# A change to a kernel

A Trainium2 kernel in raw Bass. Each change is traced through the code before it is run; then its result is given, and at the end why.

## The inputs

From the reference program:

~~~python
kernel_name = 'mk_adaln_d2_jaxref_r4_4a64d1'
~~~

The reference program's inputs, by name, type and shape:

~~~text
L0_attn_x: float32 [4, 2048, 256]
L0_attn_W_qk: float32 [512, 256]
L0_attn_b_qk: float32 [512]
L0_attn_lepe_w: float32 [256, 1, 3]
L0_attn_lepe_b: float32 [256]
L0_ffn_Win: float32 [256, 64]
L0_ffn_bin_: float32 [64]
L0_ffn_W1: float32 [64, 16]
L0_ffn_b1: float32 [64, 16]
L0_ffn_W2: float32 [64, 16]
L0_ffn_b2: float32 [64]
L0_ffn_Wout: float32 [64, 256]
L0_ffn_bout: float32 [256]
L0_c: float32 [4, 256]
L0_wmod: float32 [256, 1536]
L1_attn_Wq: float32 [256, 256]
L1_attn_Wk: float32 [256, 256]
L1_attn_Wv: float32 [256, 256]
L1_attn_Wp: float32 [256, 256]
L1_attn_bp: float32 [256]
L1_ffn_w_gate: float32 [704, 256]
L1_ffn_w_up: float32 [704, 256]
L1_ffn_w_down: float32 [256, 704]
L1_c: float32 [4, 256]
L1_wmod: float32 [256, 1536]
~~~

## The kernel

This version passes the check below. Parts that the changes do not touch are left out, as marked.

~~~python
from contextlib import ExitStack, contextmanager
import numpy as np
import concourse.bass as bass
from concourse import mybir
F32 = mybir.dt.float32
BF16 = mybir.dt.bfloat16
ALU = mybir.AluOpType
ACT = mybir.ActivationFunctionType
AX_X = mybir.AxisListType.X
P = 128
B, N, D = 4, 2048, 256
C = D // P
TB = N // P
T = B * TB
GT = 4
GN = GT * P
# ... lines 17 to 21 left out
FI = 704
FC = -(-FI // P)
QB = 16
LN_EPS = 1e-5
MAGIC = 4194304.0
SUB_ONE = 1.0 + 2.0 ** -21
SA, CA, GA, SB_, CB, GB_ = range(6)
class Tiles:
    def __init__(self, sem):
        self.sem = sem
    def start(self, eng):
        eng.sem_inc(self.sem, 2)
    def done(self, ins):
        ins.then_inc(self.sem, 1)
    def ready(self, eng, g):
        eng.wait_ge(self.sem, g + 3)
    def before(self, eng, g, n):
        eng.wait_ge(self.sem, g + 3 - n)
class Held:
    def __init__(self, eng, sem):
        self.eng, self.sem = eng, sem
    def __call__(self):
        self.eng.sem_inc(self.sem, 1)
class Order:
    def __init__(self, eng, sem):
        self.eng, self.sem, self.base, self.n = eng, sem, 0, 0
    def __call__(self, ins):
        ins.then_inc(self.sem, 1)
        self.n += 1
        self.eng.wait_ge(self.sem, self.base + self.n)
    @contextmanager
    def loop(self, count, steps):
        base, n = self.base, self.n
        with self.eng.Fori(0, count) as i:
            self.base, self.n = base + (i * steps + n), 0
            yield i
            assert self.n == steps, (self.n, steps)
        self.base, self.n = base, n + count * steps
def pipelined(order, count, stages, unroll=2):
    lags = [lag for lag, _ in stages]
    head = unroll * (-(-(max(lags) + 1) // unroll))
    steps = [0] * len(stages)
    def step(s, python_s):
        for k, (lag, f) in enumerate(stages):
            if python_s is None or lag <= python_s < count + lag:
                before = order.n
                f(s - lag, (step.parity - lag) % unroll)
                steps[k] = order.n - before
    for s in range(head):
        step.parity = s
        step(s, s)
    trips = (count - head) // unroll
    if trips > 0:
        with order.loop(trips, unroll * sum(steps)) as i:
            for u in range(unroll):
                step.parity = u
                step(i * unroll + (head + u), None)
# ... lines 79 to 84 stand in the diff
        f(k, 1)
class Core:
    def __init__(self, nc, ctx, dram):
        self.nc, self.ctx, self.dram = nc, ctx, dram
        self.x = self.sb("x", [P, T, D])
        self.mod = self.sb("mod", [P, B, 6, D])
        self.gateT = self.sb("gateT", [P, C, B])
        self.ident = self.sb("ident", [P, P])
        self.ones3 = self.sb("ones3", [3, GN], BF16)
        self.part = self.sb("part", [3, 2])
# ... lines 95 to 100 stand in the diff
    def sem(self, name):
        return self.ctx.enter_context(self.nc.semaphore(name))
    def tiles(self, name):
        return Tiles(self.sem(name))
def split3(order, core, src, out, hi, rest):
    dve = order.eng
    order(dve.tensor_copy(hi, src))
    order(dve.scalar_tensor_tensor(rest, hi, core.part[:, 0:1], src, ALU.mult, ALU.add))
# ... lines 109 to 115 stand in the diff
            ins = dve.bn_stats(st[:, b * TB + t, :], core.x[:, b * TB + t, :])
            ins.then_inc(order.sem, 1)
            order.n += 1
    dve.wait_ge(order.sem, order.base + order.n)
    order(dve.tensor_tensor(core.mean[:, :], st[:, :, 1], st[:, :, 4], ALU.add))
    order(dve.tensor_tensor(core.rstd[:, :], st[:, :, 1], st[:, :, 4], ALU.subtract))
    order(dve.tensor_scalar(core.mean[:, :], core.mean[:, :], 0.5, None, ALU.mult))
    order(dve.tensor_tensor(core.rstd[:, :], core.rstd[:, :], core.rstd[:, :], ALU.mult))
    order(dve.tensor_tensor(st[:, :, 0], st[:, :, 2], st[:, :, 5], ALU.add))
    order(dve.tensor_scalar(core.rstd[:, :], core.rstd[:, :], 0.25, LN_EPS, ALU.mult, ALU.add))
    dve.scalar_tensor_tensor(st[:, :, 1], st[:, :, 0], 1.0 / D, core.rstd[:, :], ALU.mult, ALU.add
# ... lines 127 to 132 stand in the diff
def modulation(core, layer, cT, wmod):
    nc, L = core.nc, f"m{layer}_"
    with ExitStack() as ctx:
        c_sb = core.sb(L + "c", [P, C, B], ctx=ctx)
        s_sb = core.sb(L + "s", [P, C, B], ctx=ctx)
        c_all = core.sb(L + "c_all", [P, C, B, P], ctx=ctx)
        ones = core.sb(L + "ones", [P, P], ctx=ctx)
        w_sb = core.sb(L + "w", [P, C, 6 * D], ctx=ctx)
        sign = core.sb(L + "sign", [P, B, 2, D], ctx=ctx)
        sT = core.sb(L + "sT", [P, C, B], ctx=ctx)
        loaded, silu, spread, rows, copied, o_sem = (
            core.sem(L + n) for n in ("loaded", "silu", "spread", "rows", "copied", "order"))
        CW = 3 * D // 2
        block = ctx.enter_context(nc.Block())
        @block.sync
        def _(sp):
            sp.dma_start(c_sb[:, :, :], cT.rearrange("(k p) b -> p k b", p=P)).then_inc(loaded, 16)
            sp.dma_start(w_sb[:, :, :], wmod.rearrange("(k p) n -> p k n", p=P)).then_inc(loaded, 16)
            if layer == 0:
                sp.dma_start(core.ident[:, :], core.dram["ident"]).then_inc(loaded, 16)
                sp.dma_start(core.part[:, :], core.dram["part"]).then_inc(loaded, 16)
                for b in range(B):
                    sp.dma_start(core.x[:, b * TB:(b + 1) * TB, :], core.dram["L0_attn_x"][b].rearrange(
                        "(t p) d -> p t d", p=P)).then_inc(loaded, 16)
        @block.scalar
        def _(act):
            act.wait_ge(loaded, 128 if layer == 0 else 32)
            act.activation(s_sb[:, :, :], c_sb[:, :, :], ACT.Silu).then_inc(silu, 1)
        @block.tensor
        def _(pe):
# ... lines 163 to 181 left out
        def _(dve):
            order = Order(dve, o_sem)
# ... lines 184 to 186 left out
            dve.wait_ge(silu, 1)
# ... lines 188 to 213 left out
def modulated(order, core, b, t, scale, out, done):
    dve = order.eng
    g = b * TB + t
    order(dve.tensor_scalar(out, core.x[:, g, :], core.mean[:, bass.ds(g, 1)], core.rstd[:, bass.ds(g, 1)],
                            ALU.subtract, ALU.mult))
    done(dve.tensor_tensor(out, out, core.mod[:, b, scale, :], ALU.mult))
def attention0(core):
    nc, d = core.nc, core.dram
    with ExitStack() as ctx:
        sb = lambda name, shape, dt=F32: core.sb("a0_" + name, shape, dt, ctx)
        sem = lambda name: core.sem("a0_" + name)
        tiles = lambda name: core.tiles("a0_" + name)
# ... lines 226 to 235 left out
        norm = sb("norm", [P, 2, D])
        h = sb("h", [P, 2, C, P + 1])
        hT = sb("hT", [P, 2, C, P])
# ... lines 239 to 251 left out
        loaded, var_ready, std_ready, o_sem, o_act, bias_ready, sums_ready, rot1_done, rot1_copied, rot2_done, mix_ready, taps_ready = (
            sem(n) for n in ("loaded", "var_ready", "std_ready", "order", "act_order", "bias_ready", "sums_ready",
                             "rot1_done", "rot1_copied", "rot2_done", "mix_ready", "taps_ready"))
        h_scaled, h_ready, h_turned, hT_ready, hTb_ready, k_summed, k_exp, k_ready, kv_added = (
            tiles(n) for n in ("h_scaled", "h_ready", "h_turned", "hT_ready", "hTb_ready", "k_summed", "k_exp", "k_ready",
                               "kv_added"))
        q_summed, q_exp, q_ready, pe_ready, out_summed, x_ready = (
            tiles(n) for n in ("q_summed", "q_exp", "q_ready", "pe_ready", "out_summed", "x_ready"))
        ps = core.ps
# ... lines 261 to 269 left out
        def _(sp):
            sp.dma_start(w[:, :, :], d["W_qkT"].rearrange("(k p) n -> p k n", p=P)).then_inc(loaded, 16)
            sp.dma_start(rot[:, :, :, :], d["rot"]).then_inc(loaded, 16)
            sp.dma_start(block_mask[:, :], d["block_mask"]).then_inc(loaded, 16)
            sp.dma_start(head_mask[:, :], d["head_mask"]).then_inc(loaded, 16)
            for c in range(C):
                rows = slice(c * P, (c + 1) * P)
                sp.dma_start(lepe[:, c, 0:3], d["L0_attn_lepe_w"][rows].rearrange("p o n -> p (o n)")).then_inc(loaded, 16)
                sp.dma_start(lepe[:, c, 3:4], d["L0_attn_lepe_b"][rows].rearrange("(p a) -> p a", a=1)).then_inc(loaded, 16)
            sp.dma_start(b_row[:, :], d["L0_attn_b_qk"].rearrange("(a n) -> a n", a=1).broadcast_to([3, 2 * D])
                         ).then_inc(loaded, 16)
        @block.vector
        def _(dve):
            order = Order(dve, o_sem)
# ... lines 284 to 288 left out
            dve.wait_ge(loaded, 16 * LOADS)
# ... lines 290 to 294 left out
            def batch(b):
# ... lines 296 to 331 left out
                def residual(q, p):
                    for j in range(GT):
                        g, s = b * TB + q * GT + j, j % 2
                        out_summed.ready(dve, g)
                        order(dve.tensor_scalar(z[:, s, :, :], out_ps[s][:, :, P:P + HC], 1e-6, None, ALU.add))
                        order(dve.reciprocal(z[:, s, :, :], z[:, s, :, :]))
                        order(dve.tensor_tensor(
                            att[:, s, :].rearrange("p (c h e) -> p c h e", c=C, h=HC),
                            out_ps[s][:, :, 0:P].rearrange("p c (h e) -> p c h e", h=HC),
                            z[:, s, :, :].unsqueeze(3).to_broadcast([P, C, HC, HD]), ALU.mult))
                        order(dve.tensor_tensor(att[:, s, :], pe_ps[s], att[:, s, :], ALU.add))
                        x_ready.done(dve.tensor_tensor(core.x[:, g, :], core.x[:, g, :], att[:, s, :], ALU.add))
# ... lines 344 to 349 left out
        def _(pool):
            held = Held(pool, core.sem("a0_pool_turns"))
            for s in (h_ready, hTb_ready):
                s.start(pool)
            def batch(b):
                def shifted(t, p):
                    g = b * TB + t
                    h_scaled.ready(pool, g)
                    kv_added.before(pool, g, 2)
                    held()
                    h_ready.done(pool.tensor_tensor(h[:, p, :, 0:P], norm[:, p, :].rearrange("p (c n) -> p c n", c=C),
                                                    core.mod[:, b, SA, :].rearrange("p (c n) -> p c n", c=C), ALU.add))
                def kept(t, p):
                    g = b * TB + t
                    hT_ready.ready(pool, g)
                    held()
                    hTb_ready.done(pool.tensor_copy(hTb[:, :, bass.ds(t * P + 1, P)], hT[:, p, :, :]))
                pool.wait_ge(x_ready.sem, b * TB + 2)
                held()
                pipelined(Order(pool, None), TB, [(0, shifted), (1, kept)])
# ... lines 370 to 372 left out
        def _(act):
# ... lines 374 to 377 left out
            def batch(b):
# ... lines 379 to 406 left out
        def _(pe):
            for s in (h_turned, k_summed, kv_added, q_summed, out_summed):
                s.start(pe)
            pe.wait_ge(loaded, 16 * LOADS)
            pe.wait_ge(bias_ready, 1)
            def batch(b):
# ... lines 413 to 432 left out
                pe.wait_ge(x_ready.sem, b * TB + 2)
# ... lines 434 to 465 left out
def feedforward0(core):
    nc, d = core.nc, core.dram
    with ExitStack() as ctx:
        sb = lambda name, shape, dt=F32: core.sb("f0_" + name, shape, dt, ctx)
        sem = lambda name: core.sem("f0_" + name)
        tiles = lambda name: core.tiles("f0_" + name)
# ... lines 472 to 475 left out
        w_gated = sb("w_gated", [P, B, D])
# ... lines 477 to 479 left out
        norm = sb("norm", [P, 2, D])
        h = sb("h", [P, 2, GT, D])
        hT = sb("hT", [P, 2, C, GN])
        relu = sb("relu", [P, HALF, GN])
        gT = sb("gT", [P, 2, GN])
        loaded, var_ready, std_ready, o_sem, ready = (sem(n) for n in ("loaded", "var_ready", "std_ready", "order", "ready"))
        h_scaled, h_ready, h_turned, hT_ready, s_summed, relu_ready, g_ready, out_summed, x_ready = (
            tiles(n) for n in ("h_scaled", "h_ready", "h_turned", "hT_ready", "s_summed", "relu_ready", "g_ready",
                               "out_summed", "x_ready"))
        ps = core.ps
# ... lines 490 to 492 left out
        def _(sp):
            for half in range(2):
                rows, cols = slice(half * M0, (half + 1) * M0), slice(half * HALF, (half + 1) * HALF)
                sp.dma_start(w_in[:, :, rows], d["L0_ffn_Win"].rearrange("(k p) n -> p k n", p=P)).then_inc(loaded, 16)
                for dst, name in ((w1, "L0_ffn_W1"), (b1, "L0_ffn_b1"), (w2, "L0_ffn_W2")):
                    sp.dma_start(dst[rows, :], d[name][:, cols]).then_inc(loaded, 16)
                sp.dma_start(w_out[rows, :], d["L0_ffn_Wout"]).then_inc(loaded, 16)
            sp.wait_ge(ready, 1)
            sp.dma_start(b2[0:M0, :], d["L0_ffn_b2"].rearrange("(p a) -> p a", a=1)).then_inc(loaded, 16)
            for half in range(2):
                sp.dma_start(bin_row[:, half * M0:(half + 1) * M0],
                             d["L0_ffn_bin_"].rearrange("(a n) -> a n", a=1).broadcast_to([3, M0])).then_inc(loaded, 16)
            sp.dma_start(bo_row[:, :], d["L0_ffn_bout"].rearrange("(a n) -> a n", a=1).broadcast_to([3, D])).then_inc(loaded, 16)
        @block.vector
        def _(dve):
            order = Order(dve, o_sem)
# ... lines 509 to 511 left out
            dve.wait_ge(loaded, 16 * (LOADS + 2))
# ... lines 513 to 519 left out
            def batch(b):
# ... lines 521 to 537 left out
                def residual(q, p):
                    for j in range(GT):
                        g = b * TB + q * GT + j
                        out_summed.ready(dve, g)
                        x_ready.done(dve.tensor_tensor(core.x[:, g, :], ps[:, 4 + j % 2, 0:D], core.x[:, g, :], ALU.add))
# ... lines 543 to 546 left out
        def _(pool):
            held = Held(pool, core.sem("f0_pool_turns"))
            h_ready.start(pool)
            def batch(b):
                def shifted(q, p):
                    for j in range(GT):
                        g = b * TB + q * GT + j
                        h_scaled.ready(pool, g)
                        if j == 0:
                            h_turned.before(pool, b * GB + q, 2)
                        held()
                        h_ready.done(pool.tensor_tensor(h[:, p, j, :], norm[:, j % 2, :], core.mod[:, b, SB_, :], ALU.add))
                pipelined(Order(pool, None), GB, [(0, shifted)])
# ... lines 560 to 562 left out
        def _(act):
# ... lines 564 to 566 left out
            def batch(b):
                def turned(q, p):
                    G = b * GB + q
                    h_turned.ready(act, G)
                    s_summed.before(act, G, 2)
                    hT_ready.done(act.activation(hT[:, p, :, :], ps[:, 0:C, :], ACT.Copy))
                def expand(q, p):
                    G = b * GB + q
                    s_summed.ready(act, G)
                    for j in range(HALF):
                        if j == 0:
                            g_ready.before(act, G, 1)
                        relu_ready.done(act.activation(relu[:, j, :], ps[:, 2 + p, :], ACT.Relu,
                                                       bias=b1[:, j:j + 1], scale=w1[:, j:j + 1]))
                pipelined(Order(act, None), GB, [(0, turned), (1, expand)])
# ... lines 582 to 585 left out
        def _(pe):
# ... lines 587 to 589 left out
            def batch(b):
# ... lines 591 to 613 left out
                pe.wait_ge(x_ready.sem, b * TB + 2)
# ... lines 615 to 617 left out
def attention1(core):
# ... lines 619 to 665 left out
    with ExitStack() as ctx:
        sb = lambda name, shape, dt=F32: core.sb("a1_" + name, shape, dt, ctx)
        sem = lambda name: core.sem("a1_" + name)
        tiles = lambda name: core.tiles("a1_" + name)
# ... lines 670 to 672 left out
        w_gated = sb("w_gated", [P, C, D])
        bp_row, bp3 = sb("bp_row", [3, D]), sb("bp3", [3, B, D], BF16)
        norm = sb("norm", [P, 2, D])
# ... lines 676 to 687 left out
        with ExitStack() as early:
            eb = lambda name, shape, dt=F32: core.sb("a1_" + name, shape, dt, early)
            hT = eb("hT", [P, C, GN])
# ... lines 691 to 696 left out
        loaded, var_ready, std_ready, o_sem, ready, stored, gated = (
            sem(n) for n in ("loaded", "var_ready", "std_ready", "order", "ready", "stored", "gated"))
        h_scaled, h_ready, h_turned, hT_ready, qk_summed, part_hi, part_rest, part_mid, part_lo = (
            tiles(n) for n in ("h_scaled", "h_ready", "h_turned", "hT_ready", "qk_summed", "part_hi", "part_rest",
                               "part_mid", "part_lo"))
# ... lines 702 to 705 left out
        stacked, top_in = sem("stacked"), sem("top_in")
        oT_summed, oT_ready, out_summed, x_ready = (tiles(n) for n in ("oT_summed", "oT_ready", "out_summed", "x_ready"))
        ps = core.ps
# ... lines 709 to 712 left out
        def _(sp):
            for i, name in enumerate(("WqT", "WkT")):
                sp.dma_start(w_qk[:, :, i * D:(i + 1) * D], d[name].rearrange("(k p) n -> p k n", p=P)).then_inc(loaded, 16)
            sp.dma_start(w_v[:, :, :], d["WvT"].rearrange("(k p) n -> p k n", p=P)).then_inc(loaded, 16)
            sp.dma_start(w_p[:, :, :], d["WpT"].rearrange("(k p) n -> p k n", p=P)).then_inc(loaded, 16)
            sp.dma_start(bp_row[:, :], d["L1_attn_bp"].rearrange("(a n) -> a n", a=1).broadcast_to([3, D])).then_inc(loaded, 16)
            sp.wait_ge(ready, 1)
            held = Held(sp, core.sem("a1_queue_turns"))
            with sp.Fori(0, B) as b:
                for G in range(GB):
                    for i in range(2 * C):
# ... lines 724 to 726 left out
                        if n >= 1:
                            sp.wait_ge(stored, b * (16 * GB * 2 * C) + 16 * n)
                        held()
                        sp.dma_start(scratch[i // C, i % C, :, :, G * GN:(G + 1) * GN], parts[:, n % 2, :, :]).then_inc(stored, 16)
                sp.wait_ge(stored, b * (16 * GB * 2 * C) + 16 * GB * 2 * C)
# ... lines 732 to 763 left out
        def _(dve):
            order = Order(dve, o_sem)
# ... lines 766 to 770 left out
            dve.wait_ge(loaded, 16 * (LOADS - 1))
# ... lines 772 to 776 left out
            def batch(b):
                for c in range(C):
                    ins = dve.tensor_tensor(w_gated[:, c, :], w_p[:, c, :], core.mod[:, b, GA, :], ALU.mult)
                    order(ins) if c < C - 1 else ins.then_inc(gated, 1)
# ... lines 781 to 793 left out
                def step(kind, hd, r, index, s, slot):
# ... lines 795 to 825 left out
                def residual(t, p):
                    g = b * TB + t
                    out_summed.ready(dve, g)
                    x_ready.done(dve.tensor_tensor(core.x[:, g, :], ps[:, 2 + p, 0:D], core.x[:, g, :], ALU.add))
# ... lines 830 to 833 left out
        def _(pool):
            held = Held(pool, core.sem("a1_pool_turns"))
            for s in (h_ready, vh_ready):
                s.start(pool)
            def batch(b):
                def shifted(q, p):
                    for j in range(GT):
                        g = b * TB + q * GT + j
                        h_scaled.ready(pool, g)
                        h_turned.before(pool, g, 2)
                        held()
                        h_ready.done(pool.tensor_tensor(h[:, j % 2, :], norm[:, j % 2, :], core.mod[:, b, SA, :], ALU.add))
                def head_v(hd, p):
                    n = b * H + hd
                    if not (isinstance(hd, int) and hd < 2):
                        pv_summed.ready(pool, (n - 1) * TB - 1)
                    held()
                    vh_ready.done(pool.tensor_copy(vh[:, p, :, 0:HD], v_all[:, :, bass.ds(hd * HD, HD)]))
                pipelined(Order(pool, None), GB, [(0, shifted)])
                v_kept.ready(pool, b * TB + TB - 1)
                held()
                pipelined(Order(pool, None), H, [(0, head_v)])
# ... lines 856 to 860 left out
        def _(act):
# ... lines 862 to 864 left out
            def batch(b):
                vh_ready.ready(act, b * H - 1)
                def groups(q, p):
# ... lines 868 to 871 left out
                    for i in range(2 * C):
                        n = G * 2 * C + i
                        qk_summed.ready(act, n)
                        act.wait_ge(stored, (n - 1) * 16) if not (isinstance(q, int) and q == 0 and i < 2) else None
# ... lines 876 to 908 left out
        def _(pe):
            for s in (h_turned, qk_summed, v_summed, step_filled, scores, pv_summed, oT_summed, out_summed):
                s.start(pe)
            pe.wait_ge(loaded, 16 * (LOADS - 1))
            pe.wait_ge(ready, 1)
            def batch(b):
# ... lines 915 to 939 left out
                pe.wait_ge(x_ready.sem, b * TB + 2)
# ... lines 941 to 943 left out
                def step(kind, hd, r, index, s, slot):
# ... lines 945 to 988 left out
                def head(hd, r, first, plan):
                    s = 0
                    for t, now in enumerate(plan):
                        for q in range(GB):
# ... lines 993 to 998 left out
                            elif q < len(now) + (q > 1):
                                kind, offset, index = now[q - (q > 1)]
                                step(kind, hd + offset, r + offset, index, first + s, slot_of(r, s))
                                s += 1
                heads(Order(pe, None), 0, head)
                step("out", H - 1, H - 1, 0, H * STEPS - 1, 1)
                step_read.ready(pe, (b + 1) * (H * STEPS) - 1)
                pe.wait_ge(gated, b + 1)
                def turn(t, p):
                    oT_ready.before(pe, b * TB + t, 2)
                    for c in range(C):
                        ins = pe.transpose(ps[:, p, c * P:(c + 1) * P], o_tok[:, t, c * P:(c + 1) * P], core.ident[:, :])
                    oT_summed.done(ins)
                def outs(t, p):
                    g = b * TB + t
                    oT_ready.ready(pe, g)
                    x_ready.before(pe, g, 2)
                    for c in range(C):
                        pe.matmul(ps[:, 2 + p, 0:D], oT[:, p, c, :], w_gated[:, c, :], start=(c == 0), stop=False)
                    out_summed.done(pe.matmul(ps[:, 2 + p, 0:D], core.ones3[:, 0:P], bp3[:, b, :], start=False, stop=True))
                for t in range(TB):
                    turn(t, t % 2)
                    if t >= 1:
                        outs(t - 1, (t - 1) % 2)
                outs(TB - 1, (TB - 1) % 2)
            with pe.Fori(0, B) as b:
                batch(b)
def fp4_scale(order, x, amax, scale, inv):
    dve = order.eng
    order(dve.tensor_reduce(amax, x.rearrange("p (a e) -> p a e", e=QB), AX_X, ALU.max, apply_absolute_value=True))
    order(dve.tensor_scalar(scale, amax, 1.0 / 6.0, 1e-12, ALU.mult, ALU.max))
    order(dve.reciprocal(inv, scale))
# ... lines 1031 to 1041 stand in the diff
    nc, d = core.nc, core.dram
    with ExitStack() as ctx:
        sb = lambda name, shape, dt=F32: core.sb("f1_" + name, shape, dt, ctx)
# ... lines 1045 to 1080 stand in the diff
        def _(sp):
            for i, (name, r, m, n) in enumerate(W):
                if i:
                    sp.wait_ge(w_normed, i)
                sp.dma_start(w_raw[0:m, 0:n], d[name][r:r + m, :]).then_inc(loaded, 16)
            held = Held(sp, core.sem("f1_queue_turns"))
            with sp.Fori(0, B) as b:
                with sp.Fori(0, TB) as t:
                    x_ready.ready(sp, b * TB + t)
                    held()
                    sp.dma_start(out[b, bass.ds(t * P, P), :], core.x[:, b * TB + t, :]).then_inc(stored, 16)
# ... lines 1092 to 1099 stand in the diff
            for i, (name, r, m, n) in enumerate(W):
                act.wait_ge(w_normed, i + 1)
                act.activation(w_abs[0:m, 0:n], w_t[0:m, 0:n], ACT.Abs, scale=MAGIC).then_inc(w_abs_ready, 1)
                for k in range(0, n, P):
                    act.wait_ge(w_turned, turned + 1)
                    kk = min(P, n - k)
                    if n == D:
                        at = r + (FI if name == "L1_ffn_w_up" else 0)
                        dst = w_gu[:, k // P, at:at + m]
                    else:
# ... lines 1110 to 1153 stand in the diff
                    dve.wait_ge(w_turned, turned)
                fp4_round(order, w_t[0:m, 0:n], w_abs[0:m, 0:n], ht[0:m, 0, 0:n], hq[0:m, 0, 0:n], sc,
                          lambda ins: ins.then_inc(w_quant, 1))
# ... lines 1157 to 1207 stand in the diff
                s.start(pe)
            turned = 0
            for i, (name, r, m, n) in enumerate(W):
                pe.wait_ge(w_quant, i + 1)
                for k in range(0, n, P):
                    kk = min(P, n - k)
                    if turned >= 2:
                        pe.wait_ge(w_kept, turned - 1)
# ... lines 1216 to 1253 stand in the diff
    cos, sin = np.cos(theta), np.sin(theta)
    rot = np.zeros((P, C, 2, P), np.float32)
    for i in range(half):
        c, r = 2 * i // P, 2 * i % P
        m = np.array([[cos[i], -sin[i]], [sin[i], cos[i]]], np.float32)
        rot[r:r + 2, c, 0, r:r + 2] = m
        rot[r:r + 2, c, 1, r:r + 2] = m.T
    block_mask = np.kron(np.eye(HC), np.ones((HD, HD))).astype(np.float32) / N
    head_mask = np.kron(np.eye(HC), np.ones((HD, 1))).astype(np.float32) / N
    part = np.array([[0, 0], [-1, 0], [-1, -1]], np.float32)
    return {"ident": np.eye(P, dtype=np.float32), "rot": rot, "block_mask": block_mask, "head_mask": head_mask, "part": part}
def program(nc, d, out, last=4):
    with ExitStack() as ctx:
        core = Core(nc, ctx, d)
        modulation(core, 0, d["L0_cT"], d["L0_wmod"])
# ... lines 1269 to 1297 left out
~~~

## The check

Each version is built for the chip and then run in the instruction-level simulator with its race detector on. The run must end, and the outputs must be finite and agree with the reference within bounds. A version can fail by a data race, a semaphore race, a deadlock, NaN or inf, wrong values, a read of memory that it has not written, or a refusal by the build. The simulator fills memory that was never written with NaN and refuses most reads of bytes that still belong to an earlier tile.

## Change 1, to the kernel above

~~~diff
--- before.py
+++ after.py
@@ -79,6 +79,27 @@
     for s in range(head + max(trips, 0) * unroll, count + max(lags)):
         step.parity = s
         step(s, s)
+def stream(order, per, stages):
+    counts = [0] * len(stages)
+    def step(b, s):
+        for k, (lag, f) in enumerate(stages):
+            t, at = s - lag, b
+            if t < 0:
+                if isinstance(b, int) and b == 0:
+                    continue
+                t, at = t + per, b - 1
+            if isinstance(at, int) and at == B:
+                continue
+            before = order.n
+            f(at, t)
+            counts[k] = order.n - before
+    for s in range(per):
+        step(0, s)
+    with order.loop(B - 1, per * sum(counts)) as i:
+        for s in range(per):
+            step(i + 1, s)
+    for s in range(max(lag for lag, _ in stages)):
+        step(B, s)
 def pairs(order, count, steps, f):
     with order.loop(count // 2, steps) as k:
         f(k, 0)
@@ -95,6 +116,7 @@
         self.bns = self.sb("bns", [P, T, 6])
         self.mean = self.sb("mean", [P, T])
         self.rstd = self.sb("rstd", [P, T])
+        self.shift = self.sb("shift", [P, T])
         self.ps = ctx.enter_context(nc.psum_tensor("ps", [P, 8, 512], F32))
     def sb(self, name, shape, dt=F32, ctx=None):
         return (ctx or self.ctx).enter_context(self.nc.sbuf_tensor(name, shape, dt))
@@ -109,7 +131,7 @@
     order(dve.tensor_copy(hi, rest))
     order(dve.scalar_tensor_tensor(rest, hi, core.part[:, 1:2], rest, ALU.mult, ALU.add))
     order(dve.tensor_copy(out, rest))
-def norm_stats(order, core, var_ready, std_ready):
+def norm_stats(order, core, var_ready, std_ready, stats_ready=None):
     dve, st = order.eng, core.bns
     with order.loop(B, TB) as b:
         for t in range(TB):
@@ -127,6 +149,8 @@
                              ).then_inc(var_ready, 1)
     dve.wait_ge(std_ready, 1)
     order(dve.reciprocal(core.rstd[:, :], st[:, :, 2]))
+    ins = dve.scalar_tensor_tensor(core.shift[:, :], core.mean[:, :], -1.0, core.rstd[:, :], ALU.mult, ALU.mult)
+    order(ins) if stats_ready is None else ins.then_inc(stats_ready, 1)
 def norm_sqrt(act, core, var_ready, std_ready):
     act.wait_ge(var_ready, 1)
     act.activation(core.bns[:, :, 2], core.bns[:, :, 1], ACT.Sqrt).then_inc(std_ready, 1)
@@ -1031,11 +1055,14 @@
     order(dve.tensor_scalar(inv, inv, 1.0 - 2.0 ** -23, None, ALU.mult))
 def fp4_round(order, xn, xa, t, out, scale, done):
     dve = order.eng
-    m, n = out.shape
-    order(dve.scalar_tensor_tensor(t, xa, SUB_ONE * MAGIC, xn, ALU.max, ALU.add))
-    order(dve.scalar_tensor_tensor(t, xa, SUB_ONE * MAGIC, t, ALU.max, ALU.subtract))
-    done(dve.scalar_tensor_tensor(blocks(out), blocks(t), -1.0, scale.unsqueeze(2).to_broadcast([m, n // QB, QB]),
-                                  ALU.mult, ALU.mult))
+    m, n = t.shape
+    order(dve.scalar_tensor_tensor(t, xa, SUB_ONE * MAGIC, xn, ALU.max, ALU.subtract))
+    ins = dve.scalar_tensor_tensor(t, xa, SUB_ONE * MAGIC, t, ALU.max, ALU.subtract)
+    if scale is None:
+        done(ins)
+        return
+    order(ins)
+    done(dve.tensor_tensor(blocks(out), blocks(t), scale.unsqueeze(2).to_broadcast([m, n // QB, QB]), ALU.mult))
 def blocks(ap):
     return ap.rearrange("p (a e) -> p a e", e=QB)
 def feedforward1(core, out):
@@ -1045,36 +1072,40 @@
         sem = lambda name: core.sem("f1_" + name)
         tiles = lambda name: core.tiles("f1_" + name)
         GU = 2 * FI
-        w_raw = sb("w_raw", [P, FI])
-        w_abs = sb("w_abs", [P, FI])
-        w_t = sb("w_t", [P, FI])
         w_gu = sb("w_gu", [P, C, GU])
         w_down = sb("w_down", [P, FC, D])
-        w_gated = sb("w_gated", [P, FC, D])
+        w_gated = sb("w_gated", [P, B, FC, D])
         norm = sb("norm", [P, 2, D])
         h = sb("h", [P, 2, D])
+        ht = sb("ht", [P, 2, FI])
+        hq = sb("hq", [P, 2, FI])
+        xT = sb("xT", [P, 2, C, P])
+        hT = sb("hT", [P, 2, FC, P])
+        amax, scale, inv = sb("amax", [P, FI // QB]), sb("scale", [P, 2, FI // QB]), sb("inv", [P, FI // QB])
+        xq, xn, xa, xt = sb("xq", [P, 2, D]), sb("xn", [P, 2, D]), sb("xa", [P, 2, D]), sb("xt", [P, D])
+        xamax, xscale, xinv = sb("xamax", [P, D // QB]), sb("xscale", [P, 2, D // QB]), sb("xinv", [P, D // QB])
+        with ExitStack() as early:
+            w_raw, w_abs, w_t = (core.sb("f1_" + n, [P, FI], F32, early) for n in ("w_raw", "w_abs", "w_t"))
         hn = sb("hn", [P, 2, FI])
         ha = sb("ha", [P, 2, FI])
-        ht = sb("ht", [P, 2, FI])
-        hq = sb("hq", [P, 2, FC * P])
-        xT = sb("xT", [P, 2, C, P])
         silu = sb("silu", [P, 2, FI])
-        act_h = sb("act_h", [P, 2, FI])
-        hT = sb("hT", [P, 2, FC, P])
-        amax, scale, inv = sb("amax", [P, 2, FI // QB]), sb("scale", [P, 2, FI // QB]), sb("inv", [P, 2, FI // QB])
-        xq, xn, xa, xt = sb("xq", [P, 2, D]), sb("xn", [P, 2, D]), sb("xa", [P, 2, D]), sb("xt", [P, 2, D])
-        xamax, xscale, xinv = sb("xamax", [P, 2, D // QB]), sb("xscale", [P, 2, D // QB]), sb("xinv", [P, 2, D // QB])
-        loaded, var_ready, std_ready, o_sem, o_act, w_normed, w_abs_ready, w_quant, w_turned, w_kept, gated, stored = (
-            sem(n) for n in ("loaded", "var_ready", "std_ready", "order", "act_order", "w_normed", "w_abs_ready", "w_quant", "w_turned", "w_kept",
-                             "gated", "stored"))
-        h_scaled, h_ready, x_normed, x_abs, x_quant, x_turned, xT_ready, gu_summed, silu_ready, h_normed, h_abs, h_quant, h_turned, hT_ready, out_summed, x_ready = (
-            tiles(n) for n in ("h_scaled", "h_ready", "x_normed", "x_abs", "x_quant", "x_turned", "xT_ready", "gu_summed",
-                               "silu_ready", "h_normed", "h_abs", "h_quant", "h_turned", "hT_ready", "out_summed", "x_ready"))
+        act_h = sb("act_h", [P, FI])
+        loaded, var_ready, std_ready, stats_ready, o_sem, w_normed, w_abs_ready, w_quant, w_turned, w_kept, gated, stored = (
+            sem(n) for n in ("loaded", "var_ready", "std_ready", "stats_ready", "order", "w_normed", "w_abs_ready", "w_quant",
+                             "w_turned", "w_kept", "gated", "stored"))
+        hT_begun, modulated_x = sem("hT_begun"), sem("modulated_x")
+        x_norm, h_ready, x_normed, x_abs, x_quant, x_turned, xT_ready, gu_summed, silu_ready = (
+            tiles(n) for n in ("x_norm", "h_ready", "x_normed", "x_abs", "x_quant", "x_turned", "xT_ready", "gu_summed",
+                               "silu_ready"))
+        h_normed, h_abs, h_rounded, h_quant, h_turned, hT_ready, out_summed, x_ready = (
+            tiles(n) for n in ("h_normed", "h_abs", "h_rounded", "h_quant", "h_turned", "hT_ready", "out_summed", "x_ready"))
         ps = core.ps
         flat = lambda a, n: ps[:, a:a + 3, :].rearrange("p a n -> p (a n)")[:, 0:n]
         gu_ps = [flat(0, GU), flat(3, GU)]
+        LAST = FI - (FC - 1) * P
         W = [(name, r, min(P, FI - r), D) for name in ("L1_ffn_w_gate", "L1_ffn_w_up") for r in range(0, FI, P)]
         W += [("L1_ffn_w_down", r, P, FI) for r in range(0, D, P)]
+        W_TURNS = sum(-(-n // P) for *_, n in W)
         by_block = lambda ap: ap.unsqueeze(2).to_broadcast([ap.shape[0], ap.shape[1], QB])
         block = ctx.enter_context(nc.Block())
         @block.sync
@@ -1092,8 +1123,7 @@
             sp.wait_ge(stored, 16 * T)
         @block.scalar
         def _(act):
-            order = Order(act, o_act)
-            for s in (x_abs, xT_ready, silu_ready, h_abs, hT_ready):
+            for s in (x_norm, x_abs, xT_ready, silu_ready, h_abs, hT_ready):
                 s.start(act)
             norm_sqrt(act, core, var_ready, std_ready)
             turned = 0
@@ -1110,44 +1140,55 @@
                         dst = w_down[0:kk, k // P, r:r + m]
                     act.activation(dst, ps[0:kk, turned % 2, 0:m], ACT.Copy).then_inc(w_kept, 1)
                     turned += 1
-            def batch(b):
-                def x_side(t, p):
-                    g = b * TB + t
-                    x_normed.ready(act, g)
-                    x_abs.done(act.activation(xa[:, p, :], xn[:, p, :], ACT.Abs, scale=MAGIC))
-                    x_turned.ready(act, g)
-                    gu_summed.before(act, g, 2)
-                    xT_ready.done(act.activation(xT[:, p, :, :], ps[:, 6, 0:D].rearrange("p (c n) -> p c n", c=C), ACT.Copy))
-                def h_side(t, p):
-                    g = b * TB + t
-                    gu_summed.ready(act, g)
-                    h_normed.before(act, g, 2)
-                    silu_ready.done(act.activation(silu[:, p, :], gu_ps[p][:, 0:FI], ACT.Silu))
-                    h_normed.ready(act, g)
-                    h_abs.done(act.activation(ha[:, p, :], hn[:, p, :], ACT.Abs, scale=MAGIC))
-                def h_turn(t, p):
-                    g = b * TB + t
-                    h_turned.ready(act, g)
-                    out_summed.before(act, g, 2)
-                    order(act.activation(hT[:, p, 0:4, :], ps[:, 6, :].rearrange("p (c n) -> p c n", c=4), ACT.Copy))
-                    order(act.activation(hT[:, p, 4, :], ps[:, 7, 0:P], ACT.Copy))
-                    hT_ready.done(act.activation(hT[0:FI - 5 * P, p, 5, :], ps[0:FI - 5 * P, 7, P:2 * P], ACT.Copy))
-                pipelined(order, TB, [(0, x_side), (1, h_side), (1, h_turn)])
-            with order.loop(B, 2 * TB) as b:
-                batch(b)
+            def x_normal(b, t):
+                g = b * TB + t
+                h_ready.before(act, g, 2)
+                x_norm.done(act.activation(norm[:, t % 2, :], core.x[:, g, :], ACT.Identity,
+                                           bias=core.shift[:, bass.ds(g, 1)], scale=core.rstd[:, bass.ds(g, 1)]))
+            def x_absolute(b, t):
+                g = b * TB + t
+                x_normed.ready(act, g)
+                x_quant.before(act, g, 2)
+                x_abs.done(act.activation(xa[:, t % 2, :], xn[:, t % 2, :], ACT.Abs, scale=MAGIC))
+            def x_turn(b, t):
+                g = b * TB + t
+                x_turned.ready(act, g)
+                gu_summed.before(act, g, 2)
+                xT_ready.done(act.activation(xT[:, t % 2, :, :], ps[:, 3 * (t % 2), 0:D].rearrange("p (c n) -> p c n", c=C),
+                                             ACT.Copy))
+            def gate(b, t):
+                g = b * TB + t
+                gu_summed.ready(act, g)
+                h_normed.before(act, g, 2)
+                silu_ready.done(act.activation(silu[:, t % 2, :], gu_ps[t % 2][:, 0:FI], ACT.Silu))
+            def h_absolute(b, t):
+                g = b * TB + t
+                h_normed.ready(act, g)
+                h_rounded.before(act, g, 2)
+                h_abs.done(act.activation(ha[:, t % 2, :], hn[:, t % 2, :], ACT.Abs, scale=MAGIC))
+            def h_turn(b, t):
+                g = b * TB + t
+                h_turned.ready(act, g)
+                out_summed.before(act, g, 2)
+                act.activation(hT[:, t % 2, 0:4, :], ps[:, 6, :].rearrange("p (c n) -> p c n", c=4), ACT.Copy
+                               ).then_inc(hT_begun, 1)
+                act.activation(hT[:, t % 2, 4, :], ps[:, 7, 0:P], ACT.Copy).then_inc(hT_begun, 1)
+                hT_ready.done(act.activation(hT[0:LAST, t % 2, 5, :], ps[0:LAST, 7, P:2 * P], ACT.Copy))
+            act.wait_ge(stats_ready, 1)
+            stream(Order(act, None), TB, [(0, x_normal), (2, x_turn), (4, h_turn), (3, h_absolute), (1, x_absolute), (2, gate)])
         @block.vector
         def _(dve):
             order = Order(dve, o_sem)
-            for s in (h_scaled, x_normed, x_quant, h_normed, h_quant, x_ready):
+            for s in (x_normed, x_quant, h_normed, h_rounded, x_ready):
                 s.start(dve)
-            norm_stats(order, core, var_ready, std_ready)
+            norm_stats(order, core, var_ready, std_ready, stats_ready)
             turned = 0
             for i, (name, r, m, n) in enumerate(W):
                 dve.wait_ge(loaded, 16 * (i + 1))
                 sc = scale[0:m, 0, 0:n // QB]
-                fp4_scale(order, w_raw[0:m, 0:n], amax[0:m, 0, 0:n // QB], sc, inv[0:m, 0, 0:n // QB])
+                fp4_scale(order, w_raw[0:m, 0:n], amax[0:m, 0:n // QB], sc, inv[0:m, 0:n // QB])
                 dve.wait_ge(w_normed, i)
-                dve.tensor_tensor(blocks(w_t[0:m, 0:n]), blocks(w_raw[0:m, 0:n]), by_block(inv[0:m, 0, 0:n // QB]), ALU.mult
+                dve.tensor_tensor(blocks(w_t[0:m, 0:n]), blocks(w_raw[0:m, 0:n]), by_block(inv[0:m, 0:n // QB]), ALU.mult
                                   ).then_inc(w_normed, 1)
                 dve.wait_ge(w_abs_ready, i + 1)
                 if i:
@@ -1157,51 +1198,64 @@
                 turned += -(-n // P)
             dve.wait_ge(w_kept, turned)
             dve.wait_ge(w_quant, len(W))
-            def batch(b):
-                for c in range(FC):
-                    k = min(P, FI - c * P)
-                    ins = dve.tensor_tensor(w_gated[0:k, c, :], w_down[0:k, c, :], core.mod[0:k, b, GB_, :], ALU.mult)
-                    order(ins) if c < FC - 1 else ins.then_inc(gated, 1)
-                def x_side(t, p):
-                    g = b * TB + t
-                    h_ready.before(dve, g, 2)
-                    modulated(order, core, b, t, CB, norm[:, p, :], h_scaled.done)
-                    h_ready.ready(dve, g)
-                    fp4_scale(order, h[:, p, :], xamax[:, p, :], xscale[:, p, :], xinv[:, p, :])
-                    x_normed.done(dve.tensor_tensor(blocks(xn[:, p, :]), blocks(h[:, p, :]), by_block(xinv[:, p, :]), ALU.mult))
-                    x_abs.ready(dve, g)
-                    x_turned.before(dve, g, 2)
-                    fp4_round(order, xn[:, p, :], xa[:, p, :], xt[:, p, :], xq[:, p, :], xscale[:, p, :], x_quant.done)
-                def residual(t, p):
-                    g = b * TB + t
-                    out_summed.ready(dve, g)
-                    x_ready.done(dve.tensor_tensor(core.x[:, g, :], ps[:, 7, D:2 * D], core.x[:, g, :], ALU.add))
-                def h_side(t, p):
-                    g = b * TB + t
-                    silu_ready.ready(dve, g)
-                    order(dve.tensor_tensor(act_h[:, p, :], gu_ps[p][:, FI:GU], silu[:, p, :], ALU.mult))
-                    fp4_scale(order, act_h[:, p, :], amax[:, p, :], scale[:, p, :], inv[:, p, :])
-                    h_normed.done(dve.tensor_tensor(blocks(hn[:, p, :]), blocks(act_h[:, p, :]), by_block(inv[:, p, :]), ALU.mult))
-                    h_abs.ready(dve, g)
-                    h_turned.before(dve, g, 2)
-                    fp4_round(order, hn[:, p, :], ha[:, p, :], ht[:, p, :], hq[:, p, 0:FI], scale[:, p, :], h_quant.done)
-                pipelined(order, TB, [(0, x_side), (2, residual), (1, h_side)])
-            with order.loop(B, 5 + TB * 14) as b:
-                batch(b)
+            def x_scale(b, t):
+                g, p = b * TB + t, t % 2
+                h_ready.ready(dve, g)
+                fp4_scale(order, h[:, p, :], xamax[:, :], xscale[:, p, :], xinv[:, :])
+                x_normed.done(dve.tensor_tensor(blocks(xn[:, p, :]), blocks(h[:, p, :]), by_block(xinv[:, :]), ALU.mult))
+            def x_round(b, t):
+                g, p = b * TB + t, t % 2
+                x_abs.ready(dve, g)
+                x_turned.before(dve, g, 2)
+                x_quant.ready(dve, g - 1)
+                fp4_round(order, xn[:, p, :], xa[:, p, :], xt[:, :], xq[:, p, :], xscale[:, p, :], x_quant.done)
+            def h_scale(b, t):
+                g, p = b * TB + t, t % 2
+                silu_ready.ready(dve, g)
+                h_normed.ready(dve, g - 1)
+                order(dve.tensor_tensor(act_h[:, :], gu_ps[p][:, FI:GU], silu[:, p, :], ALU.mult))
+                h_quant.before(dve, g, 2)
+                fp4_scale(order, act_h[:, :], amax[:, :], scale[:, p, :], inv[:, :])
+                h_normed.done(dve.tensor_tensor(blocks(hn[:, p, :]), blocks(act_h[:, :]), by_block(inv[:, :]), ALU.mult))
+            def h_round(b, t):
+                g, p = b * TB + t, t % 2
+                h_abs.ready(dve, g)
+                h_quant.before(dve, g, 2)
+                fp4_round(order, hn[:, p, :], ha[:, p, :], ht[:, p, :], None, None, h_rounded.done)
+            def residual(b, t):
+                g = b * TB + t
+                out_summed.ready(dve, g)
+                x_ready.done(dve.tensor_tensor(core.x[:, g, :], ps[:, 7, D:2 * D], core.x[:, g, :], ALU.add))
+            stream(order, TB, [(5, residual), (2, x_round), (4, h_round), (3, h_scale), (1, x_scale)])
         @block.gpsimd
         def _(pool):
             held = Held(pool, core.sem("f1_pool_turns"))
-            h_ready.start(pool)
-            def batch(b):
-                def shifted(t, p):
-                    g = b * TB + t
-                    h_scaled.ready(pool, g)
-                    x_normed.before(pool, g, 2)
-                    held()
-                    h_ready.done(pool.tensor_tensor(h[:, p, :], norm[:, p, :], core.mod[:, b, SB_, :], ALU.add))
-                pipelined(Order(pool, None), TB, [(0, shifted)])
-            with pool.Fori(0, B) as b:
-                batch(b)
+            for s in (h_ready, h_quant):
+                s.start(pool)
+            def x_modulate(b, t):
+                g, p = b * TB + t, t % 2
+                x_norm.ready(pool, g)
+                x_normed.before(pool, g, 2)
+                held()
+                pool.tensor_tensor(h[:, p, :], norm[:, p, :], core.mod[:, b, CB, :], ALU.mult).then_inc(modulated_x, 1)
+                pool.wait_ge(modulated_x, g + 1)
+                held()
+                h_ready.done(pool.tensor_tensor(h[:, p, :], h[:, p, :], core.mod[:, b, SB_, :], ALU.add))
+            def h_rescale(b, t):
+                g, p = b * TB + t, t % 2
+                h_rounded.ready(pool, g)
+                h_turned.before(pool, g, 2)
+                held()
+                h_quant.done(pool.tensor_tensor(blocks(hq[:, p, :]), blocks(ht[:, p, :]), by_block(scale[:, p, :]), ALU.mult))
+            def gate_weights():
+                pool.wait_ge(w_kept, W_TURNS)
+                for b in range(B):
+                    pool.tensor_tensor(w_gated[:, b, 0:FC - 1, :], w_down[:, 0:FC - 1, :],
+                                       core.mod[:, b, GB_, :].unsqueeze(1).to_broadcast([P, FC - 1, D]), ALU.mult).then_inc(gated, 1)
+                    pool.tensor_tensor(w_gated[0:LAST, b, FC - 1, :], w_down[0:LAST, FC - 1, :],
+                                       core.mod[0:LAST, b, GB_, :], ALU.mult).then_inc(gated, 1)
+            gate_weights()
+            stream(Order(pool, None), TB, [(4, h_rescale), (0, x_modulate)])
         @block.tensor
         def _(pe):
             for s in (x_turned, gu_summed, h_turned, out_summed):
@@ -1216,38 +1270,42 @@
                     pe.transpose(ps[0:kk, turned % 2, 0:m], hq[0:m, 0, k:k + kk], core.ident[0:m, 0:m]).then_inc(w_turned, 1)
                     turned += 1
             pe.wait_ge(w_kept, turned)
-            def batch(b):
-                def gate_up(t, p):
-                    g = b * TB + t
-                    x_quant.ready(pe, g)
-                    xT_ready.before(pe, g, 1)
+            def turn_x(b, t):
+                g, p = b * TB + t, t % 2
+                x_quant.ready(pe, g)
+                h_normed.before(pe, g, 2)
+                for c in range(C):
+                    ins = pe.transpose(ps[:, 3 * p, c * P:(c + 1) * P], xq[:, p, c * P:(c + 1) * P], core.ident[:, :])
+                x_turned.done(ins)
+            def gate_up(third):
+                def f(b, t):
+                    g, p = b * TB + t, t % 2
+                    if third == 0:
+                        xT_ready.ready(pe, g)
+                    a, e = third * GN, min((third + 1) * GN, GU)
                     for c in range(C):
-                        ins = pe.transpose(ps[:, 6, c * P:(c + 1) * P], xq[:, p, c * P:(c + 1) * P], core.ident[:, :])
-                    x_turned.done(ins)
-                    xT_ready.ready(pe, g)
-                    h_normed.before(pe, g, 2)
-                    for a in range(0, GU, 512):
-                        e = min(a + 512, GU)
-                        for c in range(C):
-                            ins = pe.matmul(gu_ps[p][:, a:e], xT[:, p, c, :], w_gu[:, c, a:e], start=(c == 0), stop=(c == C - 1))
-                    gu_summed.done(ins)
-                def down(t, p):
-                    g = b * TB + t
-                    h_quant.ready(pe, g)
-                    x_ready.before(pe, g, 1)
-                    for c in range(FC):
-                        k = min(P, FI - c * P)
-                        ins = pe.transpose(ps[0:k, 6 + c // 4, (c % 4) * P:(c % 4 + 1) * P], hq[:, p, c * P:c * P + k], core.ident[:, :])
-                    h_turned.done(ins)
-                    hT_ready.ready(pe, g)
-                    for c in range(FC):
-                        k = min(P, FI - c * P)
-                        ins = pe.matmul(ps[:, 7, D:2 * D], hT[0:k, p, c, :], w_gated[0:k, c, :], start=(c == 0), stop=(c == FC - 1))
-                    out_summed.done(ins)
-                pe.wait_ge(gated, b + 1)
-                pipelined(Order(pe, None), TB, [(0, gate_up), (1, down)])
-            with pe.Fori(0, B) as b:
-                batch(b)
+                        ins = pe.matmul(gu_ps[p][:, a:e], xT[:, p, c, :], w_gu[:, c, a:e], start=(c == 0), stop=(c == C - 1))
+                    if third == 2:
+                        gu_summed.done(ins)
+                return f
+            def turn_h(b, t):
+                g, p = b * TB + t, t % 2
+                h_quant.ready(pe, g)
+                x_ready.before(pe, g, 1)
+                for c in range(FC):
+                    k = min(P, FI - c * P)
+                    ins = pe.transpose(ps[0:k, 6 + c // 4, (c % 4) * P:(c % 4 + 1) * P], hq[:, p, c * P:c * P + k], core.ident[:, :])
+                h_turned.done(ins)
+            def down(b, t):
+                g, p = b * TB + t, t % 2
+                hT_ready.ready(pe, g)
+                pe.wait_ge(hT_begun, 2 * (g + 1))
+                for c in range(FC):
+                    k = min(P, FI - c * P)
+                    ins = pe.matmul(ps[:, 7, D:2 * D], hT[0:k, p, c, :], w_gated[0:k, b, c, :], start=(c == 0), stop=(c == FC - 1))
+                out_summed.done(ins)
+            pe.wait_ge(gated, 2 * B)
+            stream(Order(pe, None), TB, [(2, turn_x), (2, gate_up(0)), (4, turn_h), (2, gate_up(1)), (4, down), (2, gate_up(2))])
 def constants():
     half = D // 2
     theta = (1.0 / 10000.0 ** (np.arange(half, dtype=np.float32) / np.float32(half))).astype(np.float32)
~~~

### Trace

1. The hunks in order.
 - `stream` is new: it runs software-pipelined stages across batches, with a head, a loop of B-1, and a tail.
 - `core.shift` [P, 64] adds 256 bytes; `norm_stats` writes it and may increment `stats_ready`.
 - `fp4_round` flips the sign of its first operation and may skip the scaling.
 - `feedforward1` buffers: `w_gated` becomes [P,B,FC,D]; `w_raw`, `w_abs`, `w_t` are released before `hn`, `ha`, `silu`; `act_h`, `amax`, `inv`, `xt`, `xamax`, `xinv` become single; `hq` narrows to FI.
 - ACT takes over the normalization; Pool takes over the modulation, `hq` scaling and `w_gated`; `xT` transposes move from bank 6 to bank 0 or 3; PE splits `gate_up` in thirds.

2. `stream` by hand, per=16. In the head, step(0,0) runs only lag 0; a lag-2 stage has t=-2 and is skipped by `b == 0`. In the loop b=i+1, so at s=0 lag 2 gives t=14, batch i. The tail step(4,s) skips t>=0 by `at == B` and runs t<0 in batch 3. A lag-5 stage gets s=0..4, tiles 11..15. Every stage runs 64 times.
   The loop's declared count is 16*sum(counts), and each loop step runs every stage once, so the assertion `self.n == steps` holds. With `Order(act, None)` all counts are 0.

3. Is `fp4_round` still right? Before: max+xn, then max-t = -rounded, times -1. Now max-xn, then max-t = +rounded. At 0.25: 4194306-0.25 ties at spacing 0.5, going to 4194306, giving 0. At 2.5: 10485757.5 goes to 10485758, giving 2. At 5: 20971515 goes to 20971516, giving 4. At 2 exactly, 2^23-2 is exact. Just above 2 the difference may lie below 2^23 with finer spacing, but still rounds to 2. A negative xn now takes the old positive side.

4. Normalization: `core.shift` = -mean*rstd, then ACT computes x*rstd+shift. The Trainium skill gives ACTIVATE scale and bias as [128,1] pointer operands with one fused multiply-add. `rstd` completes under `order(...)` before the shift operation increments `stats_ready`; ACT waits for 1. Both operands are written first.

5. Space: core is about 65536+24576+3.9 KB = 94 KB. The phase: w_gu 11264, w_down 6144, w_gated 24576, norm and h 4096, ht and hq 11264, xT 2048, hT 6144, small scales about 960, x buffers 7168, hn, ha, silu 16896, act_h 2816: about 93.4 KB. The total of about 187 KB is well under 208 KiB. Attention phases grow by 256 bytes; their totals cannot be formed.

6. Aliasing: `hn` covers `w_raw` and most or all of `w_abs`; `ha` covers `w_t`. DVE writes `hn` only after `dve.wait_ge(w_kept, turned)` and `dve.wait_ge(w_quant, len(W))`; ACT writes `ha` after `h_normed`, which follows them. ACT's last Abs precedes that quantization, and the last weight DMA was waited for through `loaded`. Every old access is ordered.

7. `gate_weights`: 6*2+6*2+2*6 = 36 turns, equal to `W_TURNS`, so `w_down` is full. The last chunk uses 64 rows, as does `hT[0:k]` in `down`. It increments `gated` 8 times; PE waits 2*B=8. The total is demanded, so no partial order matters. All operands are SBUF, legal for Pool.

8. PSUM: `turn_x(g)` writes bank 3*(g%2), the first bank of its own `gu_ps[p]`. Could tile g-2 still be read there? `h_normed.before(pe, g, 2)` requires h_normed(g-2), which follows the DVE read; that read followed `silu_ready`, so ACT's too. Then `gate_up(0)` waits `xT_ready`, so ACT has copied the transpose before the overwrite. Meanwhile `h_scale` reads the other parity. No collision.

9. Banks 6 and 7: `turn_h(g)` waits `x_ready.before(pe, g, 1)`, so residual(g-1) has read bank 7. `down(g)` waits `hT_ready` and hT_begun>=2(g+1), covering all three ACT copies. ACT cannot increment for g+1 early, since turn_h(g+1) stands after down(g) on PE. Thus for g=0 exactly two increments meet the wait of 2.

10. Single buffers on DVE. `xinv`: x_scale(g) rewrites it, but x_round(g-1), earlier in that step, waited x_abs(g-1), which follows x_normed(g-1). `xt`: `x_quant.ready(dve, g - 1)`. `act_h` and `inv`: `h_normed.ready(dve, g - 1)`. At g=0 these ask for 2, supplied by `start`. `scale[p]` waits h_quant(g-2), its Pool reader. `ht[p]` waits the same. These close.

11. Double buffers. `norm[p]`: h_ready(g-2). `h[p]`: x_normed(g-2); the in-place second Pool operation waits `modulated_x` g+1, the completion wait the skill requires between Pool instructions that may meet across cores. `xa[p]`: x_quant(g-2). `ha[p]`: h_rounded(g-2). `silu[p]`: h_normed(g-2). `xT[p]`: gu_summed(g-2). `hT[p]`: out_summed(g-2). `hq[p]`: h_turned(g-2). `xq[p]`: x_turned(g-2). For `xn[p]` and `hn[p]`, DVE's previous rounding waited ACT's Abs. At g=0, `hq[0]` from the weights was read by PE before the w_kept that DVE awaited.

12. Deadlock, at general step s.
 - DVE: residual(s-5), x_round(s-2), h_round(s-4), h_scale(s-3), x_scale(s-1) need out_summed, x_abs, h_abs, silu_ready, h_ready: all produced in step s-1 or before.
 - Pool: h_rescale(s-4) needs DVE's step s; x_modulate(s) needs ACT's first stage.
 - PE: turn_x(s-2) needs DVE's step s; gu0 needs ACT x_turn, whose only predecessor in the step is x_normal; turn_h(s-4) needs Pool h_rescale and DVE residual; down needs ACT h_turn, placed before ACT's other waits.
 - ACT: gate(s-2), last, needs PE's gu2, last.
   The graph is acyclic. Pool's initial wait on w_kept depends on ACT, PE and DVE weight work, none of which waits for Pool.

13. Starts: x_norm, x_abs, xT_ready, silu_ready, h_abs, hT_ready on ACT; x_normed, x_quant, h_normed, h_rounded, x_ready on DVE; h_ready, h_quant on Pool; x_turned, gu_summed, h_turned, out_summed on PE. None is missing, and the removed `h_scaled` has no remaining printed user in this phase.

14. Output: SP stores x[g] after `x_ready.ready`; residual(g) writes it once, after x_normal(g) read it through the chain. The batch index `w_gated[0:k, b, c, :]` matches g's batch since `stream` passes b-1 for wrapped tiles.

15. No fault was found. The riskiest new access is the transpose into the gate bank, closed by `h_normed.before(pe, g, 2)` and `xT_ready.ready(pe, g)`. Residual doubt lies in register-offset bias and scale on ACT and in small numerical shifts near rounding ties. The forecast is a pass.

Verdict before the run: it passes the check (chance of passing: 85 in 100).

### Result

The version passed the check.

## Why change 1 passed

A near version deadlocked:

~~~text
DeadlockException: Deadlock detected!
simulate(): machine quiescent with 6 timeline(s) still parked — deadlock:
  Core 0: PE waits for PL, PL waits for ACT, ACT waits for PE.
  The program has branches, so an instruction said to be still to come may never run.
  Core 0: PE is stuck at I-18866 (EventSemaphore, just before kernel.py:1297): f1_h_quant (Sem216) is 2 and must be >= 3. PL I-18355 (TensorTensor, kernel.py:1249) would add 1, but comes 5 instructions after I-18347, where PL is stuck; 31 more instructions would add to it.
[cut]
~~~

From that version to this one:

~~~diff
--- before.py
+++ after.py
@@ -1176,5 +1176,5 @@
                 hT_ready.done(act.activation(hT[0:LAST, t % 2, 5, :], ps[0:LAST, 7, P:2 * P], ACT.Copy))
             act.wait_ge(stats_ready, 1)
-            stream(Order(act, None), TB, [(2, x_turn), (4, h_turn), (0, x_normal), (3, h_absolute), (1, x_absolute), (2, gate)])
+            stream(Order(act, None), TB, [(0, x_normal), (2, x_turn), (4, h_turn), (3, h_absolute), (1, x_absolute), (2, gate)])
         @block.vector
         def _(dve):
@@ -1256,5 +1256,5 @@
                                        core.mod[0:LAST, b, GB_, :], ALU.mult).then_inc(gated, 1)
             gate_weights()
-            stream(Order(pool, None), TB, [(0, x_modulate), (4, h_rescale)])
+            stream(Order(pool, None), TB, [(4, h_rescale), (0, x_modulate)])
         @block.tensor
         def _(pe):
~~~

The easiest place to break was the stage order inside one step of `stream`: each engine runs its list in order, so a wait in an early stage holds back every later one. That rule comes from the code's lists and the message.

In the near version Pool ran `(0, x_modulate)` before `(4, h_rescale)`, and ACT ran `(4, h_turn)` before `(0, x_normal)`. The message has `f1_h_quant` at 2, needing 3. `start` gives 2, and `h_quant.ready(pe, g)` asks for g+3, so PE stood at `turn_h` for tile 0, in step 4. Pool had not reached `h_rescale(0)`; it was likely held in `x_modulate(4)` by `x_norm.ready(pool, g)`. ACT was likely in `h_turn(0)` at `h_turned.ready(act, g)`, with `x_normal(4)` behind it. PE, Pool and ACT closed the circle.

Here `[(4, h_rescale), (0, x_modulate)]` lets Pool supply `h_quant` once DVE's `h_round(0)` is done, without waiting for `x_norm` of tile 4. `[(0, x_normal), (2, x_turn), (4, h_turn), ...]` supplies `x_norm` before ACT waits for PE. By the code either move alone breaks this circle; not run.

On a chip. No chip run of this version is shown, and a pass in the simulator leaves that open.

The trace in hindsight. Step 12 decided it: it put Pool's `h_rescale` on DVE's step and `x_modulate` on "ACT's first stage", the two orders the near version reversed.

It has one false clause: "down needs ACT h_turn, placed before ACT's other waits". `h_turn` is third in ACT's list, behind `h_ready.before` in `x_normal` and `x_turned.ready` and `gu_summed.before` in `x_turn`. No cycle follows, because PE issues `turn_x` first in its list.

Step 11 stretches a rule: the Trainium skill's GPSIMD Engine Reference asks for a completion wait where one core reads partitions that another core wrote, and both `x_modulate` operations cover the same partitions of `h` from partition 0, so that rule does not demand the `modulated_x` wait here, though the wait is sound.

The sums recount: 36 turns, 93376 bytes for the phase, 8 `gated` increments. Step 6's overlap of `hn` with `w_raw` and `w_abs` assumes a stack-like allocator that is not printed. The pass settles, in the simulator, step 15's doubts about register-offset bias and scale and about rounding ties.

To carry over. When a change reorders or merges pipeline stages on several in-order engines, walk one step of every engine's list together and check that no early stage waits on something whose producer sits behind another engine's wait for a later stage here.
